# A change to a kernel

A Trainium2 kernel in Tile. Each change is traced through the code before it is run; then its result is given, and at the end why.

## The inputs

From the reference program:

~~~python
kernel_name = 'mk_decoder_postln_d2_seqx_r4_3867a3'
~~~

The reference program's inputs, by name, type and shape:

~~~text
x: float32 [4, 512, 512]
ctx_512: float32 [4, 512, 128]
L0_attn_Wq: float32 [512, 512]
L0_attn_bq: float32 [512]
L0_attn_Wk: float32 [512, 512]
L0_attn_bk: float32 [512]
L0_attn_Wv: float32 [512, 512]
L0_attn_bv: float32 [512]
L0_attn_Wo: float32 [512, 512]
L0_attn_bo: float32 [512]
L0_ffn_w_gate: float32 [2048, 512]
L0_ffn_w_up: float32 [2048, 512]
L0_ffn_w_down: float32 [512, 2048]
L1_attn_Wq: float32 [512, 512]
L1_attn_bq: float32 [512]
L1_attn_Wk: float32 [512, 512]
L1_attn_bk: float32 [512]
L1_attn_Wv: float32 [512, 512]
L1_attn_bv: float32 [512]
L1_attn_Wo: float32 [512, 512]
L1_attn_bo: float32 [512]
L1_xattn_Wq: float32 [128, 128]
L1_xattn_Wk: float32 [128, 128]
L1_xattn_gamma_raw: float32 []
L1_ffn_router_w: float32 [16, 512]
L1_ffn_router_bias: float32 [16]
L1_ffn_Wu: float32 [16, 512, 256]
L1_ffn_Wg: float32 [16, 512, 256]
L1_ffn_Wd: float32 [16, 256, 512]
L1_ffn_Su: float32 [1, 512, 512]
L1_ffn_Sg: float32 [1, 512, 512]
L1_ffn_Sd: float32 [1, 512, 512]
~~~

## The kernel

This version passes the check below. Parts that the changes do not touch are left out, as marked.

~~~python
import math
from contextlib import ExitStack, contextmanager, nullcontext
from itertools import chain, count
import numpy as np
import concourse.bass as bass
import concourse.tile as tile
from concourse import mybir
from concourse.bass import ts
from concourse.masks import make_causal_mask, make_identity
from concourse._compat import with_exitstack
F32 = mybir.dt.float32
BF16 = mybir.dt.bfloat16
U32 = mybir.dt.uint32
AF = mybir.ActivationFunctionType
ALU = mybir.AluOpType
AX = mybir.AxisListType
PSUM = bass.MemoryType.PSUM
P = 128
B, S, D = 4, 512, 512
NT = S // P
NK = D // P
NE = 16
NF = 2048
TOPK = max(1, int(S * 0.3))
NEG = -1e30
LOWEST = -3.4028235e38
LN_EPS = 1e-5
Q_EPS = 1e-5
MAGIC = 12582912.0
ORDER = mybir.DependencyInfo(mybir.DependencyClass.NoSync, mybir.DependencyReason.DATA)
SYNC = mybir.DependencyInfo(mybir.DependencyClass.Sync, mybir.DependencyReason.DATA)
@with_exitstack
def decoder_kernel(ctx: ExitStack, tc: tile.TileContext, a: dict, out: bass.AP):
    nc = tc.nc
    V, A, G, T = nc.vector, nc.scalar, nc.gpsimd, nc.tensor
    const = ctx.enter_context(tc.tile_pool(name="const", bufs=1))
    small = ctx.enter_context(tc.tile_pool(name="small", bufs=4))
    ps = {}
    @contextmanager
    def psum(pairs, tps, mms):
        with tc.tile_pool(name="ps_sc", bufs=pairs, space=PSUM) as sc, tc.tile_pool(
            name="ps_tp", bufs=tps, space=PSUM
        ) as tp, tc.tile_pool(name="ps_mm", bufs=mms, space=PSUM) as mm:
            ps.update(sc=sc, tp=tp, mm=mm)
            yield
    def psum_pair():
        return ps["sc"].tile([P, 2, 512], F32, tag="sc", name="sc")
    def psum_tp(dt=F32, n=4):
        return ps["tp"].tile([P, n, P], dt, tag="tp", name="tp")
    def psum_mm():
        return ps["mm"].tile([P, 512], F32, tag="mm", name="mm")
    ident = const.tile([P, P], F32, tag="ident", name="ident")
    make_identity(nc, ident)
    ident16 = const.tile([P, P], BF16, tag="ident16", name="ident16")
    make_identity(nc, ident16)
    mask16 = const.tile([P, P], BF16, tag="mask16", name="mask16")
    make_causal_mask(nc, mask16, NEG)
    eps_t = const.tile([P, 1], F32, tag="eps", name="eps_t")
    G.memset(eps_t, LN_EPS)
    ones = const.tile([P, P], F32, tag="ones", name="ones")
    G.memset(ones, 1.0)
    had = const.tile([P, P], F32, tag="had", name="had")
    nc.sync.dma_start(had, a["hadamard"])
    iota_i = const.tile([P, NE], mybir.dt.int32, tag="iotai", name="iota_i")
    G.iota(iota_i, pattern=[[1, NE]], base=0, channel_multiplier=0)
    iota = const.tile([P, NE], F32, tag="iota", name="iota")
    V.tensor_copy(iota, iota_i)
    thr = const.tile([P, B * NT], F32, tag="thr", name="thr")
    ctx_parts = [tc.dram_tile([P, B * S], BF16, name=f"ctx_part{k}") for k in range(3)]
    keys = [tc.dram_tile([P, 8, B * S], BF16, name=f"keys{k}") for k in range(2)]
    X = []
    for b in range(B):
        xb = const.tile([P, NT, D], F32, tag=f"x{b}", name=f"x{b}")
        X.append(xb)
    def load_x(b):
        nc.sync.dma_start(
            X[b], a["x"][ts(b, S), :].rearrange("(t p) d -> p t d", p=P)
        )
    def layernorm(b, x=None):
        x = X[b] if x is None else x
        st = small.tile([P, NT, 6], F32, tag="bst", name="bst")
        mv = small.tile([P, NT, 2], F32, tag="bmv", name="bmv")
        for i in range(NT):
            V.bn_stats(st[:, i, :], x[:, i, :])
            V.bn_aggr(mv[:, i, :], st[:, i, :])
        sd = small.tile([P, NT], F32, tag="bsd", name="bsd")
        A.activation(sd, mv[:, :, 1], AF.Sqrt, bias=eps_t)
        rs = small.tile([P, NT], F32, tag="brs", name="brs")
        V.reciprocal(rs, sd)
        for i in range(NT):
            V.tensor_scalar(
                x[:, i, :], x[:, i, :], mv[:, i, 0:1], rs[:, i : i + 1],
                ALU.subtract, ALU.mult,
            )
    def transposed(b, dst, scale=None):
        for i in range(NT):
            tp = psum_tp()
            for c in range(NK):
                T.transpose(tp[:, c, :], X[b][:, i, ts(c, P)], ident)
            if i % 2:
                A.activation(dst[:, :, ts(i, P)], tp, AF.Copy, scale=scale or 1.0)
            elif scale is None:
                V.tensor_copy(dst[:, :, ts(i, P)], tp)
            else:
                V.tensor_scalar(dst[:, :, ts(i, P)], tp, scale, None, ALU.mult)
    def self_attention(pre, first, background=lambda: None):
        HD, NG, NJ = 32, 4, 4
        scale = 1.0 / math.sqrt(HD)
        multiply, transpose = in_order()
        with tc.tile_pool(name=pre + "w", bufs=1) as wp, tc.tile_pool(
            name=pre + "qkv", bufs=2
        ) as qp, tc.tile_pool(name=pre + "o", bufs=2) as po:
            w = {}
            bias = {}
            for k in "qkvo":
                if k in "qk":
                    bias[k] = wp.tile([P, NK], F32, tag="b" + k, name=pre + "b" + k)
                    nc.scalar.dma_start(bias[k], a[f"{pre}_attn_b{k}"])
                else:
                    bias[k] = wp.tile([P, D], F32, tag="b" + k, name=pre + "b" + k)
# ... lines 121 to 123 left out
                w[k] = wp.tile([P, NK, D], F32, tag="w" + k, name=pre + "w" + k)
# ... lines 125 to 127 left out
            pick = wp.tile([P, P], BF16, tag="pick", name="pick")
# ... lines 129 to 131 left out
            PM = []
            late_keys = wp.tile([P, S], F32, tag="late", name="late_keys")
            G.memset(late_keys, 0.0)
            make_causal_mask(nc, late_keys[:, S - P :], NEG)
            VA = []
            for k in range(2):
                t = wp.tile([P, NT, NJ, 32], BF16, tag=f"pm{k}", name=f"pm{k}")
                G.memset(t, 0.0)
                PM.append(t)
                t = wp.tile([P, NT, 4 * NG, HD], F32, tag=f"va{k}", name=f"va{k}")
                VA.append(t)
            XT, Q, K, ST, NM, O, F = {}, {}, {}, {}, {}, {}, {}
            def load(b):
                XT[b] = qp.tile([P, NK, S], F32, tag="xt", name="xt")
                if first:
                    nc.sync.dma_start(
                        XT[b], a["xT"][:, ts(b, S)].rearrange("(c p) t -> p c t", p=P)
                    )
                    load_x(b)
            def turned(b, i):
                if not first:
                    tp = psum_tp()
                    for c in range(NK):
                        transpose(tp[:, c, :], X[b][:, i, ts(c, P)], ident)
                    A.copy(XT[b][:, :, ts(i, P)], tp)
                G.tensor_tensor(X[b][:, i, :], X[b][:, i, :], bias["o"], ALU.add)
            def project(b, f, k):
                xt = XT[b]
                if k == "q" and f == 0:
                    Q[b] = qp.tile([P, NK, S], F32, tag="qT", name="qT")
                    K[b] = qp.tile([P, NK, S], F32, tag="kT", name="kT")
# ... lines 163 to 187 left out
            def maxima(n, i):
                b, g = divmod(n, NG)
                if n not in ST:
                    ST[n] = po.tile([P, NT, NJ], F32, tag="st", name="st")
# ... lines 192 to 201 left out
                for r in range(NJ):
                    e = po.tile([P, m * P], BF16, tag="e", name="e")
# ... lines 204 to 207 left out
            def parts(n):
                st, pm = ST[n], PM[n % 2]
                rest = po.tile([P, NT, NJ], F32, tag="rest", name="rest")
                V.tensor_scalar(pm[:, :, :, 0], st, -1.0, None, ALU.mult)
                V.scalar_tensor_tensor(
                    rest, st, -1.0, pm[:, :, :, 0], ALU.mult, ALU.subtract
                )
                V.tensor_copy(pm[:, :, :, 1], rest)
                V.tensor_tensor(pm[:, :, :, 2], rest, pm[:, :, :, 1], ALU.subtract)
            def least(n):
                tp = psum_tp(BF16)
                for i in range(NT):
                    transpose(
                        tp[:, i, :], PM[n % 2][:, i].rearrange("p j e -> p (j e)"), ident16
                    )
                NM[n] = po.tile([P, S], BF16, tag="nmT", name="nmT")
                A.copy(NM[n], tp.rearrange("p i t -> p (i t)"))
            PR = {}
            def softmax(n, kb):
# ... lines 227 to 229 left out
                p = PR[n, kb] = po.tile(
# ... lines 231 to 247 left out
            def values(n):
                b, g = divmod(n, NG)
                o, t = psum_mm(), psum_tp().rearrange("p n t -> p (n t)")
                for to, left in ((t, None), (o, VA[b % 2])):
# ... lines 252 to 258 left out
                    u = po.tile([P, S], F32, tag="us" if left is None else "u", name="u", bufs=1)
# ... lines 260 to 263 left out
                if g == 0:
                    O[b] = po.tile([P, NG, S], F32, tag="oT", name="oT", bufs=1)
                F[n] = sums, u
            def finish(n):
                b, g = divmod(n, NG)
                sums, u = F.pop(n)
                for i in range(NT):
                    V.reciprocal(sums[:, ts(i, P)], sums[:, ts(i, P)])
                V.tensor_tensor(O[b][:, g, :], u, sums, ALU.mult)
            def output(b):
                x = X[b]
                st = small.tile([P, NT, 6], F32, tag="bst", name="bst")
                mv = small.tile([P, NT, 2], F32, tag="bmv", name="bmv")
# ... lines 277 to 288 left out
                sd = small.tile([P, NT], F32, tag="bsd", name="bsd")
                A.activation(sd, mv[:, :, 1], AF.Sqrt, bias=eps_t)
                rs = small.tile([P, NT], F32, tag="brs", name="brs")
# ... lines 292 to 304 left out
            def begin(n):
                for _, (f, k) in zip(range(n), begun):
                    for _ in project(0, f, k):
                        yield
                    yield
# ... lines 310 to 349 left out
    def in_order():
        last = []
        def pinned(op):
            def call(*args, **kw):
                ins = op(*args, **kw)
                if last:
                    tc.add_manual_dep(ins.ins, last[0].name, ORDER, reason="in_order")
                last[:] = [ins.ins]
            return call
        return pinned(T.matmul), pinned(T.transpose)
    XD, XG, XP = 16, 8, 8
    KPART = (0, 1, 2, 0, 1, 2, 0, 1)
    def split_context(pool):
        for b in range(B):
            ct = pool.tile([P, S], F32, tag="ct", name="ct")
            nc.sync.dma_start(ct, a["ctxT"][:, ts(b, S)])
            G.tensor_scalar(ct, ct, 0.25, None, ALU.mult)
            for k in range(3):
                c = pool.tile([P, S], BF16, tag=f"ct{k}", name=f"ct{k}")
# ... lines 369 to 377 left out
        one = pool.tile([P, S], BF16, tag="ct0", name="ct0")
# ... lines 379 to 389 left out
    def cross_attention(background):
        HD, NG, NJ, NP = XD, XG, 4, XP
        multiply, transpose = in_order()
        with tc.tile_pool(name="ck", bufs=1) as kp, tc.tile_pool(
            name="cx", bufs=2
        ) as xp, tc.tile_pool(name="cpt", bufs=3) as pt, tc.tile_pool(
            name="co", bufs=2
        ) as po:
            zero = kp.tile([P, D], F32, tag="zero", name="zero")
            G.memset(zero, 0.0)
            KS, KL, VA, XL = [], [], [], []
            for k in range(2):
                KS.append(kp.tile([P, NG, S], BF16, tag=f"ks{k}", name=f"ks{k}"))
                KL.append(kp.tile([P, NG, S], BF16, tag=f"kl{k}", name=f"kl{k}"))
                t = kp.tile([P, NT, NG, 32], F32, tag=f"va{k}", name=f"va{k}")
                V.memset(t, 1.0)
                VA.append(t)
            for k in range(3):
                t = kp.tile([P, NT, NJ, 32], BF16, tag=f"xl{k}", name=f"xl{k}")
                V.memset(t, 0.0)
                XL.append(t)
            def load(b):
                nc.sync.dma_start(KS[b % 2], keys[0][:, :, ts(b, S)])
                nc.sync.dma_start(KL[b % 2], keys[1][:, :, ts(b, S)])
                cv = xp.tile([P, NT, P], F32, tag="cv", name="cv")
                nc.sync.dma_start(
                    cv, a["ctx"][ts(b, S), :].rearrange("(t p) d -> p t d", p=P)
                )
                G.tensor_copy(
                    VA[b % 2][:, :, :, :HD], cv.rearrange("p t (g e) -> p t g e", e=HD)
                )
            def mine(n):
                b, g = divmod(n, NG)
                return X[b][:, :, g * NJ * HD : (g + 1) * NJ * HD].rearrange(
                    "p i (j e) -> p i j e", e=HD
                )
            XS, QS, QL, NM = {}, {}, {}, {}
            def split(n):
# ... lines 428 to 430 left out
                xs = XS[n] = xp.tile([P, NT, NJ, NP, HD], BF16, tag="xs", name="xs")
                QS[n] = xp.tile([P, NJ, NT, P], BF16, tag="qs", name="qs", bufs=4)
                rest = xp.tile([P, NT, NJ, HD], F32, tag="rest", name="rest")
# ... lines 434 to 441 left out
            def turn(n, h):
                tp = psum_tp(BF16, 8)
                for k in range(8):
                    j, i = divmod(k, NT)
                    transpose(
                        tp[:, k, :], XS[n][:, i, 2 * h + j].rearrange("p k e -> p (k e)"), ident16
                    )
                A.copy(QS[n][:, 2 * h : 2 * h + 2], tp.rearrange("p (j i) t -> p j i t", i=NT))
            def maxima(n, i, h):
                b, g = divmod(n, NG)
                if i == h == 0:
                    NM[n] = po.tile([P, NT, NJ], F32, tag="nm", name="nm")
# ... lines 454 to 468 left out
            def least(n):
                tp = psum_tp(BF16)
                for i in range(NT):
                    transpose(
                        tp[:, i, :], XL[n % 3][:, i].rearrange("p j e -> p (j e)"), ident16
                    )
                ql = QL[n] = xp.tile([P, NT * P], BF16, tag="ql", name="ql")
                A.copy(ql, tp.rearrange("p i t -> p (i t)"))
            def softmax(n, kb):
                b, g = divmod(n, NG)
                p = pt.tile([P, NJ, S], F32, tag="p", name="p")
# ... lines 480 to 494 left out
            def values(n, kb, o, p):
                b, g = divmod(n, NG)
                for j in range(NJ):
                    multiply(
                        o[32 * j : 32 * (j + 1), :], VA[b % 2][:, kb, g, :], p[:, j, :],
                        start=(kb == 0), stop=(kb == NT - 1),
                    )
            def finish(n, o):
                b, g = divmod(n, NG)
                oT = po.tile([P, S], F32, tag="oT", name="oT")
# ... lines 505 to 510 left out
                ri = small.tile([P, NT, NJ], F32, tag="ri", name="ri")
                V.reciprocal(ri, tv[:, :, :, HD])
                oc = po.tile([P, NT, NJ, HD], F32, tag="oc", name="oc")
# ... lines 514 to 556 left out
    def ternary(pool, stage, name, rows, cols):
        src = a[name].rearrange("(c p) o -> p c o", p=P)
        nc_, step = rows // P, 1024
        q = pool.tile([P, nc_, cols], BF16, tag=name, name=name + "_q")
# ... lines 561 to 565 left out
        def load(p):
            shape = src[:, p[0], p[1]].shape
            w = stage.tile(list(shape), F32, tag="w", name="w")
            nc.sync.dma_start(w, src[:, p[0], p[1]])
            return w
        def steps():
            part = small.tile([P, len(pieces)], F32, tag="wpart", name="wpart")
# ... lines 573 to 577 left out
            tot = small.tile([P, 1], F32, tag="wtot", name="wtot")
# ... lines 579 to 583 left out
            inv = small.tile([P, 1], F32, tag="winv", name="winv")
# ... lines 585 to 591 left out
        mean = pool.tile([P, 1], F32, tag=name + "m", name=name + "_m")
        return q, mean, steps()
    def ffn0(gate, up, down):
        NC, H = NF // P, NF // 2
        c2 = float(np.float32(1.0 / np.sqrt(NF)))
        with tc.tile_pool(name="fx", bufs=2) as xp, tc.tile_pool(
            name="fh", bufs=3
        ) as hp, tc.tile_pool(name="fy", bufs=3) as yp:
            (wg, mg, _), (wu, mu, _), (wd, md, _) = gate, up, down
            pe, dve, act, pool = ({} for _ in range(4))
            def then(order, ins):
                if order:
                    tc.add_manual_dep(ins.ins, order[0].name, ORDER, reason="in_order")
                order[0] = ins.ins
            def v(op, *args):
                then(dve, getattr(V, op)(*args))
            def multiply(*args, **kw):
                then(pe, T.matmul(*args, **kw))
            def transpose(*args):
                then(pe, T.transpose(*args))
            def act_copy(*args):
                then(act, A.copy(*args))
            def act_fn(*args, **kw):
                then(act, A.activation(*args, **kw))
            def g(op, *args):
                then(pool, getattr(G, op)(*args))
            def part(t):
                return X[t // NT][:, t % NT, :]
            state = [{} for _ in range(B * NT)]
            def scales(m, r, c):
                v("tensor_scalar", m, m, c, Q_EPS, ALU.mult, ALU.max)
                v("reciprocal", r, m)
                v("tensor_scalar", r, r, 128.0, c, ALU.mult, ALU.mult)
            def largest(t):
                d = state[t]
                m = small.tile([P, 1], F32, tag="qm", name="qm")
                v("tensor_reduce", m, part(t), AX.X, ALU.max, True)
                d["r"] = small.tile([P, 1], F32, tag="qr", name="qr")
                scales(m, d["r"], 1.0)
                for k, w in (("sg", mg), ("su", mu)):
                    d[k] = small.tile([P, 1], F32, tag=k, name=k)
                    g("tensor_scalar", d[k], m, w, 1.0 / 128.0, ALU.mult, ALU.mult)
            def integers(t):
                d = state[t]
                tq = xp.tile([P, D], F32, tag="t", name="t")
                d["xq"] = xp.tile([P, D], BF16, tag="xq", name="xq")
                v("tensor_scalar", tq, part(t), d["r"], MAGIC, ALU.mult, ALU.add)
                v("tensor_scalar", d["xq"], tq, MAGIC, 127.0, ALU.subtract, ALU.min)
            def turned(t):
                d = state[t]
                tp = psum_tp(BF16)
                for c in range(NK):
                    transpose(tp[:, c, :], d["xq"][:, ts(c, P)], ident16)
                d["xqT"] = xp.tile([P, NK, P], BF16, tag="xqT", name="xqT")
                act_copy(d["xqT"], tp)
            def first(t, f):
                d = state[t]
                d[f] = pp = psum_pair()
                for j, w in enumerate((wg, wu)):
                    for c in range(NK):
                        multiply(
                            pp[:, j, :], d["xqT"][:, c, :], w[:, c, ts(f, 512)],
                            start=(c == 0), stop=(c == NK - 1),
                        )
                d["g"] = hp.tile([P, 512], F32, tag="g", name="g")
                act_fn(d["g"], pp[:, 0, :], AF.Silu, scale=d["sg"])
            def gated(t, f):
                d = state[t]
                d["h", f] = hp.tile([P, 512], F32, tag="h", name="h")
                v(
                    "scalar_tensor_tensor", d["h", f], d[f][:, 1, :], d["su"], d["g"],
                    ALU.mult, ALU.mult,
                )
            def by_feature(t, f):
                d = state[t]
                tp = psum_tp()
                for c in range(4):
                    transpose(tp[:, c, :], d["h", f][:, ts(c, P)], ident)
                d["hT", f] = hp.tile([P, 4, P], F32, tag="hT", name="hT")
                act_copy(d["hT", f], tp)
            def within(t, f):
                d = state[t]
                if f == 0:
                    d["y"] = yp.tile([P, NF], F32, tag="y", name="y")
                    d["z"] = yp.tile([P, NF], F32, tag="z", name="z")
                ph = psum_mm()
                for c in range(4):
                    multiply(ph[:, ts(c, P)], d["hT", f][:, c, :], had, start=True, stop=True)
                act_copy(d["y"][:, ts(f, 512)], ph)
            def level(t, n, half, on):
                d = state[t]
                src, dst = (d["y"], d["z"]) if n % 2 == 0 else (d["z"], d["y"])
                src, dst = (
                    x[:, ts(half, H)].rearrange("p (a s k) -> p a s k", s=2, k=P << n)
                    for x in (src, dst)
                )
                for k, op in enumerate((ALU.add, ALU.subtract)):
                    on("tensor_tensor", dst[:, :, k, :], src[:, :, 0, :], src[:, :, 1, :], op)
            def halves(t):
                y, z = state[t]["y"], state[t]["z"]
                v("tensor_tensor", y[:, :H], z[:, :H], z[:, H:], ALU.add)
                g("tensor_tensor", y[:, H:], z[:, :H], z[:, H:], ALU.subtract)
            def largest2(t):
                d = state[t]
                m = small.tile([P, 1], F32, tag="qm2", name="qm2")
                v("tensor_reduce", m, d["y"], AX.X, ALU.max, True)
                d["r2"] = small.tile([P, 1], F32, tag="qr2", name="qr2")
                scales(m, d["r2"], c2)
                d["sd"] = small.tile([P, 1], F32, tag="sd", name="sd")
                g("tensor_scalar", d["sd"], m, md, 1.0 / 128.0, ALU.mult, ALU.mult)
                act_fn(d["y"], d["y"], AF.Copy, bias=MAGIC, scale=d["r2"])
            def integers2(t):
                d = state[t]
                d["yq"] = hp.tile([P, NF], BF16, tag="yq", name="yq", bufs=2)
                v("tensor_scalar", d["yq"], d["y"], MAGIC, 127.0, ALU.subtract, ALU.min)
            def turned2(t):
                d = state[t]
                d["yqT"] = hp.tile([P, NC, P], BF16, tag="yqT", name="yqT", bufs=2)
                for half in range(2):
                    tp = psum_tp(BF16, 8)
                    for c in range(8):
                        transpose(tp[:, c, :], d["yq"][:, ts(8 * half + c, P)], ident16)
                    act_copy(d["yqT"][:, ts(half, 8), :], tp)
            def last(t):
                d = state[t]
                d["pd"] = psum_mm()
                for c in range(NC):
                    multiply(
                        d["pd"], d["yqT"][:, c, :], wd[:, c, :], start=(c == 0), stop=(c == NC - 1)
                    )
            def residual(t):
                d, x, (b, i) = state[t], part(t), divmod(t, NT)
                v("scalar_tensor_tensor", x, d["pd"], d["sd"], x, ALU.mult, ALU.add)
                if i == 0:
                    d["mv"] = small.tile([P, NT, 2], F32, tag="bmv", name="bmv")
                else:
                    d["mv"] = state[t - 1]["mv"]
                st = small.tile([P, 6], F32, tag="bst1", name="bst1")
                v("bn_stats", st, x)
                v("bn_aggr", d["mv"][:, i, :], st)
                if i == NT - 1:
                    sd = small.tile([P, NT], F32, tag="bsd", name="bsd")
                    act_fn(sd, d["mv"][:, :, 1], AF.Sqrt, bias=eps_t)
                    d["rs"] = sd
            def normalized(t):
                d = state[t]
                rs = small.tile([P, NT], F32, tag="brs", name="brs")
                v("reciprocal", rs, d["rs"])
                for i in range(NT):
                    x = X[t // NT][:, i, :]
                    v(
                        "tensor_scalar", x, x, d["mv"][:, i, 0:1], rs[:, i : i + 1],
                        ALU.subtract, ALU.mult,
                    )
            total = B * NT
            def at(q, behind, work, *args):
                t, f = divmod(q - behind, 4)
                if f == 0 and 0 <= t < total:
                    work(t, *args)
# ... lines 751 to 753 left out
            for q in range(4 * total + 17):
                if q < 4 * total:
                    first(*divmod(q, 4))
                if 1 <= q <= 4 * total:
                    by_feature(*divmod(q - 1, 4))
                if 2 <= q <= 4 * total + 1:
                    within(*divmod(q - 2, 4))
                at(q, -1, turned)
                at(q, 12, turned2)
# ... lines 763 to 773 left out
                at(q, 15, residual)
                t, f = divmod(q - 16, 4)
                if f == 0 and t >= 0 and t % NT == NT - 1:
                    normalized(t)
                if q < 4 * total:
                    gated(*divmod(q, 4))
    class Similarities:
        def __init__(self, pool):
            self.pool, self.b = pool, None
            self.w = []
            for k in "qk":
                w = pool.tile([P, P], F32, tag="sw" + k, name="sw" + k)
                nc.sync.dma_start(w, a[f"L1_xattn_W{k}"])
                self.w.append(w)
        def tile(self, b, i, tag="sim"):
            if self.b != b:
                self.b = b
                cT = self.pool.tile([P, S], F32, tag="scT", name="scT")
                nc.sync.dma_start(cT, a["ctxT"][:, ts(b, S)])
                self.qk = []
                for k in range(2):
                    ps = psum_tp().rearrange("p n t -> p (n t)")
                    T.matmul(ps, self.w[k], cT, start=True, stop=True)
                    t = self.pool.tile([P, S], F32, tag=f"sqk{k}", name=f"sqk{k}")
                    V.tensor_copy(t, ps)
                    self.qk.append(t)
            ps = psum_tp().rearrange("p n t -> p (n t)")
            T.matmul(ps, self.qk[0][:, ts(i, P)], self.qk[1], start=True, stop=True)
            s = self.pool.tile([P, S], F32, tag=tag, name=tag)
            A.activation(s, ps, AF.Copy, scale=float(np.float32(1.0 / (math.sqrt(32.0) * 4))))
            return s
    STEPS = 10
    proved = const.tile([P, B * NT], F32, tag="proved", name="proved")
    def select(sims, b, tiles):
# ... lines 808 to 810 left out
        s = [sims.tile(b, i, f"sim{i}") for i in tiles]
        def tile_(tag, *shape, bufs=1):
            return pool.tile([P, *shape], F32, tag=tag + key, name=tag + key, bufs=bufs)
        yield
        hi, lo = tile_("hi", n), tile_("lo", n)
        for k in range(n):
# ... lines 817 to 823 left out
        def signs(to, bias):
            for k in range(n):
                e = pool.tile([P, S], BF16, tag="junk", name="junk", bufs=2)
                A.activation(
                    e, s[k], AF.Sign, bias=bias[:, k : k + 1], accum_out=to[:, k : k + 1]
                )
        yield
        for step in range(STEPS):
            signs(c, mid)
# ... lines 833 to 836 left out
            G.tensor_tensor(mid, mid, d, ALU.add)
            yield
        G.tensor_scalar(w, w, 1.01, None, ALU.mult)
        G.tensor_tensor(mid, mid, w, ALU.subtract)
        signs(c, mid)
        m8 = tile_("m8", n, 8)
        for k in range(n):
            y = pool.tile([P, S], F32, tag="y", name="y")
            A.activation(y, s[k], AF.Relu, bias=mid[:, k : k + 1])
            V.scalar_tensor_tensor(y, y, -1e30, s[k], ALU.mult, ALU.add)
            V.max(m8[:, k, :], y)
        yield
        G.tensor_scalar(c, c, -0.5, TOPK - 1 - S / 2.0, ALU.mult, ALU.add)
        oh = tile_("oh", n, 8)
# ... lines 851 to 858 left out
        G.tensor_scalar(neg, thr[:, at], -1.0, None, ALU.mult)
        yield
        signs(c, neg)
        G.tensor_scalar(c, c, S - 2.0 * TOPK + 1, None, ALU.add)
# ... lines 863 to 866 left out
        G.tensor_tensor(proved[:, at], c, neg, ALU.mult)
        yield
    def select_again(sims):
        every = small.tile([P, 1], F32, tag="every", name="every")
        V.tensor_reduce(every, proved, AX.X, ALU.min)
        ps_ = psum_mm()
        T.matmul(ps_[:, :1], ones, every, start=True, stop=True)
        many = small.tile([1, 1], mybir.dt.int32, tag="many", name="many")
        V.tensor_copy(many, ps_[:1, :1])
        with tc.If(nc.values_load(many[:1, :1], min_val=0, max_val=P) < P):
            for b in range(B):
                for i in range(NT):
                    s = sims.tile(b, i)
                    for n in range((TOPK - 1) // 8 + 1):
                        m8 = small.tile([P, 8], F32, tag="m8", name="m8")
                        V.max(m8, s)
                        if n < (TOPK - 1) // 8:
                            V.match_replace(s, m8, s, LOWEST)
                    k = (TOPK - 1) % 8
                    V.tensor_copy(thr[:, b * NT + i : b * NT + i + 1], m8[:, k : k + 1])
    def mix_adjacency(b, sims, ap, half, rest):
        adj = ap.tile([P, NT, S], F32, tag="adj", name="adj")
        for i in range(NT):
            s = sims.tile(b, i)
            sg = ap.tile([P, S], F32, tag="sg", name="sg")
# ... lines 892 to 896 left out
        for i in range(NT):
            tp = psum_tp()
            for c in range(NT):
                T.transpose(tp[:, c, :], adj[:, c, ts(i, P)], ident)
            u = ap.tile([P, S], F32, tag="u", name="u")
            V.tensor_tensor(u, tp.rearrange("p c t -> p (c t)"), adj[:, i, :], ALU.add)
            V.tensor_scalar(u, u, half, None, ALU.mult)
            x = X[b][:, i, :]
            V.scalar_tensor_tensor(x, x, rest, u, ALU.mult, ALU.add)
        layernorm(b)
    F = 256
    TT = B * NT
    NB = (2 * B * S + NE * (P - 1)) // P
    NS = 3
    LS = -(-NB // NS)
    NBP = NS * LS
    def experts(xs, ys):
        with tc.tile_pool(name="mx", bufs=1) as xp:
            acc = [
                xp.tile([P, NT, D], F32, tag=f"acc{b}", name=f"acc{b}") for b in range(2)
            ] + X[2:]
            rw = xp.tile([P, NK, NE], F32, tag="rw", name="rw")
            nc.sync.dma_start(rw, a["router_w"].rearrange("(c p) e -> p c e", p=P))
            rb = xp.tile([P, NE], F32, tag="rb", name="rb")
            nc.sync.dma_start(rb, a["router_bias"].partition_broadcast(P))
            swu = xp.tile([P, NK, 2 * F], F32, tag="swu", name="swu")
            nc.sync.dma_start(swu, a["Su"].rearrange("(c p) f -> p c f", p=P))
            swg = xp.tile([P, NK, 2 * F], F32, tag="swg", name="swg")
            nc.sync.dma_start(swg, a["Sg"].rearrange("(c p) f -> p c f", p=P))
            swd = xp.tile([P, 2 * F // P, D], F32, tag="swd", name="swd")
            nc.sync.dma_start(swd, a["Sd"].rearrange("(c p) o -> p c o", p=P))
            ones16 = xp.tile([P, P], BF16, tag="ones16", name="ones16")
            G.memset(ones16, 1.0)
            lower = xp.tile([P, P], BF16, tag="lower", name="lower")
# ... lines 931 to 934 left out
            jidx_i = xp.tile([1, NBP], mybir.dt.int32, tag="jidxi", name="jidx_i")
            G.iota(jidx_i, pattern=[[1, NBP]], base=0, channel_multiplier=0)
            jidx = xp.tile([1, NBP], F32, tag="jidx", name="jidx")
            V.tensor_copy(jidx, jidx_i)
            oh = [xp.tile([P, TT, NE], F32, tag=f"oh{k}", name=f"oh{k}") for k in range(2)]
            sel16 = xp.tile([P, TT, NE], BF16, tag="sel16", name="sel16")
            wt = [xp.tile([P, TT], F32, tag=f"wt{k}", name=f"wt{k}") for k in range(2)]
            xT = []
            def route(b):
                pr = psum_mm()
                for c in range(NK):
                    T.matmul(
                        pr[:NE, :], rw[:, c, :], xT[b][:, c, :], start=(c == 0), stop=(c == NK - 1)
                    )
                lT = xp.tile([NE, S], F32, tag="lT", name="lT", bufs=2)
                A.copy(lT, pr[:NE, :])
                pl = psum_mm()
                lg = xp.tile([P, NT, NE], F32, tag="lg", name="lg", bufs=2)
                for i in range(NT):
                    T.transpose(pl[:, ts(i, NE)], lT[:, ts(i, P)], ident[:NE, :NE])
                V.tensor_copy(lg, pl[:, : NT * NE].rearrange("p (i e) -> p i e", e=NE))
                nm = small.tile([P, NT], F32, tag="rm", name="rm")
                V.tensor_reduce(nm, lg, AX.X, ALU.max)
                ex = xp.tile([P, NT, NE], F32, tag="ex", name="ex", bufs=2)
# ... lines 959 to 965 left out
                for i in range(NT):
                    t = b * NT + i
                    m8 = small.tile([P, 8], F32, tag="rm8", name="rm8")
                    V.max(m8, lg[:, i, :])
                    ix = small.tile([P, 8], U32, tag="rix", name="rix")
                    V.max_index(ix, m8, lg[:, i, :])
                    fx = small.tile([P, 8], F32, tag="rfx", name="rfx")
# ... lines 973 to 979 left out
                for k in range(2):
                    pk = xp.tile([P, NT, NE], F32, tag="pk", name="pk", bufs=2)
                    V.tensor_tensor(pk, oh[k][:, tb, :], ex, ALU.mult)
                    V.tensor_reduce(wt[k][:, tb], pk, AX.X, ALU.add)
                den = small.tile([P, NT], F32, tag="rden", name="rden")
# ... lines 985 to 988 left out
            def shared(b, acc):
                for half in range(2):
                    h = xp.tile([P, F // P, S], F32, tag="sh", name="sh", bufs=2)
                    for f in range(F // P):
                        col = ts(half * (F // P) + f, P)
                        pp = psum_pair()
                        for j, w in enumerate((swu, swg)):
                            for c in range(NK):
                                T.matmul(
                                    pp[:, j, :], w[:, c, col], xT[b][:, c, :],
                                    start=(c == 0), stop=(c == NK - 1),
                                )
                        s = xp.tile([P, S], F32, tag="ss", name="ss", bufs=2)
                        A.activation(s, pp[:, 0, :], AF.Silu)
                        V.tensor_tensor(h[:, f, :], pp[:, 1, :], s, ALU.mult)
                    for k in range(NT // 2):
                        po = psum_pair()
                        for i in range(2):
                            for f in range(F // P):
                                T.matmul(
                                    po[:, i, :], h[:, f, ts(2 * k + i, P)],
                                    swd[:, half * (F // P) + f, :],
                                    start=(f == 0), stop=(f == F // P - 1),
                                )
                        two = slice(2 * k, 2 * k + 2)
                        V.tensor_tensor(
                            acc[:, two, :], po, (acc if half else X[b])[:, two, :], ALU.add
                        )
            with tc.tile_pool(name="sims3", bufs=1) as sp, tc.tile_pool(name="adj", bufs=2) as ap:
                sims = Similarities(sp)
                select_again(sims)
                gam = sp.tile([P, 1], F32, tag="gam", name="gam")
                nc.sync.dma_start(gam, a["gamma"].partition_broadcast(P))
                A.activation(gam, gam, AF.Sigmoid)
                half = sp.tile([P, 1], F32, tag="half", name="half")
                V.tensor_scalar(half, gam, 0.5, None, ALU.mult)
                rest = sp.tile([P, 1], F32, tag="rest", name="rest")
                V.tensor_scalar(rest, gam, -1.0, 2.0, ALU.mult, ALU.add)
                for b in range(B):
                    mix_adjacency(b, sims, ap, half, rest)
                    t = xp.tile([P, NK, S], F32, tag=f"xT{b}", name=f"xT{b}")
                    transposed(b, t)
                    xT.append(t)
                    route(b)
            pc, pn = psum_mm(), psum_mm()
            cnt = pc[:, : TT * NE].rearrange("p (t e) -> p t e", e=NE)
            T.matmul(
# ... lines 1036 to 1048 left out
            nb = xp.tile([P, NE], F32, tag="nb", name="nb")
# ... lines 1050 to 1052 left out
            end = xp.tile([P, NE], F32, tag="end", name="end")
# ... lines 1054 to 1056 left out
            first = xp.tile([P, NE], F32, tag="first", name="first")
            V.tensor_tensor(first, end, nb, ALU.subtract)
            V.tensor_scalar(first, first, float(P), None, ALU.mult)
            row = xp.tile([P, TT, NE], F32, tag="row", name="row")
# ... lines 1061 to 1064 left out
            for k in range(2):
                r = xp.tile([P, TT, NE], F32, tag="prow", name="prow", bufs=2)
                V.tensor_tensor(r, row, oh[k], ALU.mult)
                pf = xp.tile([P, TT], F32, tag=f"pf{k}", name=f"pf{k}")
                V.tensor_reduce(pf, r, AX.X, ALU.add)
                pi = xp.tile([P, TT], U32, tag=f"pi{k}", name=f"pi{k}")
                V.tensor_copy(pi, pf)
                pos.append(pi)
            cmp = acc[1][0:1].rearrange("p i d -> p (i d)")[:, : NBP * NE]
            cmp = cmp.rearrange("p (j e) -> p j e", e=NE)
            V.tensor_tensor(
                cmp, end[0:1, :].unsqueeze(1).to_broadcast([1, NBP, NE]),
                jidx.unsqueeze(2).to_broadcast([1, NBP, NE]), ALU.is_le,
            )
            eb = xp.tile([1, NBP], F32, tag="eb", name="eb")
            V.tensor_reduce(eb, cmp, AX.X, ALU.add)
            V.tensor_scalar(eb, eb, NE - 1.0, None, ALU.min)
            ebi = xp.tile([1, NBP], mybir.dt.int32, tag="ebi", name="ebi")
            V.tensor_copy(ebi, eb)
            new = xp.tile([1, NBP], F32, tag="new", name="new")
            V.tensor_tensor(new[:, 1:], eb[:, 1:], eb[:, : NBP - 1], ALU.not_equal)
            newi = xp.tile([1, NBP], mybir.dt.int32, tag="newi", name="newi")
            V.tensor_copy(newi[:, 1:], new[:, 1:])
            sent = []
            for t in chain(range(2 * NT, TT), range(2 * NT)):
                b, i = divmod(t, NT)
                for k in range(2):
                    d = G.indirect_dma_start(
# ... lines 1093 to 1098 left out
            for b in range(3):
                shared(b, acc[b])
            with tc.tile_pool(name="mw", bufs=1) as wp, tc.tile_pool(name="mh", bufs=3) as hp:
                wug = [wp.tile([P, NK, 2, F], F32, tag=f"wug{s}", name=f"wug{s}") for s in range(NS)]
                wd = [wp.tile([P, F // P, D], F32, tag=f"wd{s}", name=f"wd{s}") for s in range(NS)]
                last = None
                for k in range(LS):
                    for s in range(NS):
                        j = s * LS + k
                        with tc.issue_after(last.ins) if last else nullcontext():
# ... lines 1109 to 1114 left out
                        for q, n in enumerate("ug"):
                            nc.sync.dma_start(
                                wug[s][:, :, q, :],
                                a["W" + n][bass.ds(e, 1)].rearrange("o (c p) f -> p (o c) f", p=P),
                                **kw,
# ... lines 1120 to 1123 left out
                        xb = hp.tile([P, D], F32, tag="xb", name="xb")
                        d = nc.sync.dma_start(xb, xs[ts(j, P), :])
                        for e in sent:
                            tc.add_manual_dep(d.ins, e.ins.name, SYNC, reason="all rows are there")
                        tp = psum_tp()
                        for c in range(NK):
                            T.transpose(tp[:, c, :], xb[:, ts(c, P)], ident)
                        xbT = hp.tile([P, NK, P], F32, tag="xbT", name="xbT")
                        V.tensor_copy(xbT, tp)
                        pp = psum_pair()
                        for c in range(NK):
                            T.matmul(
                                pp[:, 0, :], xbT[:, c, :], wug[s][:, c, :, :].rearrange("p q f -> p (q f)"),
                                start=(c == 0), stop=(c == NK - 1),
                            )
                        sl = hp.tile([P, F], F32, tag="sl", name="sl")
                        A.activation(sl, pp[:, 0, :F], AF.Silu)
                        h = hp.tile([P, F], F32, tag="h", name="h")
                        V.tensor_tensor(h, pp[:, 0, F:], sl, ALU.mult)
                        th = psum_mm()
                        for c in range(F // P):
                            T.transpose(th[:, ts(c, P)], h[:, ts(c, P)], ident)
                        hT = hp.tile([P, F // P, P], F32, tag="hT", name="hT")
                        A.copy(hT, th[:, :F].rearrange("p (c t) -> p c t", t=P))
                        for c in range(F // P):
                            T.matmul(
                                pp[:, 1, :], hT[:, c, :], wd[s][:, c, :],
                                start=(c == 0), stop=(c == F // P - 1),
                            )
                        yb = hp.tile([P, D], F32, tag="yb", name="yb")
                        A.copy(yb, pp[:, 1, :])
                        nc.scalar.dma_start(ys[ts(j, P), :], yb)
                shared(B - 1, acc[B - 1])
                for b in range(B):
                    for i in range(NT):
                        t = b * NT + i
                        for k in range(2):
                            y = hp.tile([P, D], F32, tag="yg", name="yg", bufs=4)
                            G.indirect_dma_start(
                                out=y, out_offset=None, in_=ys,
                                in_offset=bass.IndirectOffsetOnAxis(pos[k][:, t : t + 1], 0),
                            )
                            V.scalar_tensor_tensor(
                                acc[b][:, i, :], y, wt[k][:, t : t + 1], acc[b][:, i, :],
                                ALU.mult, ALU.add,
                            )
                    layernorm(b, acc[b])
                    nc.sync.dma_start(out[b].rearrange("(t p) d -> p t d", p=P), acc[b])
    xs = tc.dram_tile([NBP * P, D], F32, name="xs")
    ys = tc.dram_tile([NBP * P, D], F32, name="ys")
    def selecting(batches, pool, before=()):
        sims = Similarities(pool)
        def alternate(b):
            halves = [select(sims, b, (0, 1)), select(sims, b, (2, 3))]
            while halves:
                for h in list(halves):
                    if next(h, halves) is halves:
                        halves.remove(h)
                    else:
                        yield
        steps = chain(before, chain.from_iterable(alternate(b) for b in batches))
        return steps, lambda: next(steps, None)
    with tc.tile_pool(name="sims", bufs=1) as mp:
        selection, background = selecting((0, 1), mp, split_context(mp))
        with psum(3, 1, 1):
            self_attention("L0", True, background)
            for _ in selection:
                pass
    with tc.tile_pool(name="tern", bufs=1) as qp:
        with tc.tile_pool(name="tst", bufs=2) as sp, psum(3, 1, 1):
# ... lines 1194 to 1197 left out
            def quantize():
                if next(calls) % 2:
                    next(weights, None)
            cross_attention(quantize)
            for _ in weights:
                pass
        with psum(2, 2, 2):
            ffn0(*ffn)
    with tc.tile_pool(name="sims2", bufs=1) as mp:
        selection, background = selecting((2, 3), mp)
        with psum(3, 1, 1):
            self_attention("L1", False, background)
            for _ in selection:
                pass
    with psum(2, 2, 2):
        experts(xs, ys)
def _laid_out(i):
    c = np.ascontiguousarray
# ... lines 1216 to 1238 left out
def kernel(**inputs):
# ... lines 1240 to 1244 left out
    for name, v in arrays.items():
        dt = mybir.dt.from_np(v.dtype)
        aps[name] = nc.dram_tensor(f"in_{name}", v.shape, dt, kind="ExternalInput").ap()
    out = nc.dram_tensor("out_0", (B, S, D), F32, kind="ExternalOutput").ap()
# ... lines 1249 to 1254 left out
~~~

## The check

Each version is built for the chip and then run in the instruction-level simulator with its race detector on. The run must end, and the outputs must be finite and agree with the reference within bounds. A version can fail by a data race, a semaphore race, a deadlock, NaN or inf, wrong values, a read of memory that it has not written, or a refusal by the build. The simulator fills memory that was never written with NaN and refuses most reads of bytes that still belong to an earlier tile. Tile gives a tile its slot at its first write; tiles of one tag take their slots in the order in which the code first writes them, while other ready work may be reordered; a deadlock over slots is found when the kernel is built.

## Change 1, to the kernel above

~~~diff
--- before.py
+++ after.py
@@ -1001,6 +1001,7 @@
                         s = xp.tile([P, S], F32, tag="ss", name="ss", bufs=2)
                         A.activation(s, pp[:, 0, :], AF.Silu)
                         V.tensor_tensor(h[:, f, :], pp[:, 1, :], s, ALU.mult)
+                        yield
                     for k in range(NT // 2):
                         po = psum_pair()
                         for i in range(2):
@@ -1014,6 +1015,7 @@
                         V.tensor_tensor(
                             acc[:, two, :], po, (acc if half else X[b])[:, two, :], ALU.add
                         )
+                        yield
             with tc.tile_pool(name="sims3", bufs=1) as sp, tc.tile_pool(name="adj", bufs=2) as ap:
                 sims = Similarities(sp)
                 select_again(sims)
@@ -1097,7 +1099,8 @@
                         tc.declare_no_dep(d.ins, e.ins, reason="rows of their own")
                     sent.append(d)
             for b in range(3):
-                shared(b, acc[b])
+                for _ in shared(b, acc[b]):
+                    pass
             with tc.tile_pool(name="mw", bufs=1) as wp, tc.tile_pool(name="mh", bufs=3) as hp:
                 wug = [wp.tile([P, NK, 2, F], F32, tag=f"wug{s}", name=f"wug{s}") for s in range(NS)]
                 wd = [wp.tile([P, F // P, D], F32, tag=f"wd{s}", name=f"wd{s}") for s in range(NS)]
@@ -1105,6 +1108,8 @@
                 for k in range(LS):
                     for s in range(NS):
                         j = s * LS + k
+                        if j == NB:
+                            continue
                         with tc.issue_after(last.ins) if last else nullcontext():
                             e = nc.sync.value_load(ebi[0:1, j : j + 1], min_val=0, max_val=NE - 1)
                             kw = {}
@@ -1131,20 +1136,19 @@
                         xbT = hp.tile([P, NK, P], F32, tag="xbT", name="xbT")
                         V.tensor_copy(xbT, tp)
                         pp = psum_pair()
-                        for c in range(NK):
-                            T.matmul(
-                                pp[:, 0, :], xbT[:, c, :], wug[s][:, c, :, :].rearrange("p q f -> p (q f)"),
-                                start=(c == 0), stop=(c == NK - 1),
-                            )
+                        for n in range(2 * F // P):
+                            q, f = divmod(n, F // P)
+                            for c in range(NK):
+                                T.matmul(
+                                    pp[:, 0, ts(n, P)], wug[s][:, c, q, ts(f, P)], xbT[:, c, :],
+                                    start=(c == 0), stop=(c == NK - 1),
+                                )
                         sl = hp.tile([P, F], F32, tag="sl", name="sl")
                         A.activation(sl, pp[:, 0, :F], AF.Silu)
-                        h = hp.tile([P, F], F32, tag="h", name="h")
-                        V.tensor_tensor(h, pp[:, 0, F:], sl, ALU.mult)
-                        th = psum_mm()
-                        for c in range(F // P):
-                            T.transpose(th[:, ts(c, P)], h[:, ts(c, P)], ident)
                         hT = hp.tile([P, F // P, P], F32, tag="hT", name="hT")
-                        A.copy(hT, th[:, :F].rearrange("p (c t) -> p c t", t=P))
+                        V.tensor_tensor(
+                            hT.rearrange("p c t -> p (c t)"), pp[:, 0, F:], sl, ALU.mult
+                        )
                         for c in range(F // P):
                             T.matmul(
                                 pp[:, 1, :], hT[:, c, :], wd[s][:, c, :],
@@ -1153,12 +1157,17 @@
                         yb = hp.tile([P, D], F32, tag="yb", name="yb")
                         A.copy(yb, pp[:, 1, :])
                         nc.scalar.dma_start(ys[ts(j, P), :], yb)
-                shared(B - 1, acc[B - 1])
+                rest = shared(B - 1, acc[B - 1])
                 for b in range(B):
+                    if b == B - 1:
+                        for _ in rest:
+                            pass
                     for i in range(NT):
                         t = b * NT + i
+                        if t % 3 != 2:
+                            next(rest, None)
                         for k in range(2):
-                            y = hp.tile([P, D], F32, tag="yg", name="yg", bufs=4)
+                            y = hp.tile([P, D], F32, tag="yg", name="yg", bufs=8)
                             G.indirect_dma_start(
                                 out=y, out_offset=None, in_=ys,
                                 in_offset=bass.IndirectOffsetOnAxis(pos[k][:, t : t + 1], 0),
~~~

### Trace

1. Hunks in order.
 - `shared` gains a `yield` after each `h[:, f, :]` and one after each `acc[:, two, :]`. Tags `sh`, `ss` and the `sc` pairs are involved.
 - The calls for b = 0..2 become `for _ in shared(...)`.
 - `if j == NB: continue` touches `xs`, `ys`, `ebi` and `newi` at one block.
 - The up/gate product is written feature-major: four column groups of 128 in `pp[:, 0, :]`, with `wug[s]` stationary and `xbT` moving.
 - `h` (tag of `hp`) and `th` (tag `mm`) go. `hT` is written by VectorE directly.
 - `rest = shared(B - 1, ...)` is stepped between the final gathers, and `yg` goes from `bufs=4` to `bufs=8`.

2. Generator conversion. Does every body still run? For b = 0..2 the `for` loop exhausts each generator. The last one yields per half F // P = 2 times and NT // 2 = 2 times, so 8 in all. Calls `next(rest, None)` occur at t = 0, 1, 3, 4, 6, 7, 9, 10, which makes 8 before b = 3. The call at t = 10 runs the final add and stops on its trailing `yield`. At b = 3 `for _ in rest` ends it, and at t = 12, 13, 15 `next` returns None. `acc[3]` is `X[3]`, and all writes by `shared` are traced before the first `acc[3]` accumulation. The name `rest` formerly held a [P, 1] tile, last used by `mix_adjacency` under `sims3`, so the rebinding harms nothing.

3. The skipped block. NB = (4096 + 16·127) // 128 = 6128 // 128 = 47; LS = 16; NBP = 48. j = s·16 + k equals 47 only at k = 15, s = 2, the last trip, so no later trip needs its `last`. Can a token lie in block 47? The sum of ceil(count/128) is at most floor(6128/128) = 47 blocks, numbered 0..46, so no `pos` row should reach 6016. Some of the lines that form `row` are left out. By the count, the unwritten rows of `ys` are not gathered.

4. The new matmul. `2 * F // P` = 4. n = 0, 1 give q = 0 (Wu), f = 0, 1; n = 2, 3 give q = 1 (Wg). Stationary `wug[s][:, c, q, ts(f, P)]` is [128, 128] with a unit step; moving `xbT[:, c, :]` is [128, 128]. The output is [feature, token] at columns 128n. K runs over c = 0..3 on both sides with the same (c p) split. Both operands are F32 in SBUF and the output is F32 in PSUM, all legal.

5. Four groups share one bank. Does `start` of group n + 1 damage group n? By the Trainium skill's PSUM page, first_mm clears bits over the bank and not data. Group n has had its c = 3 add before group n + 1 starts in traced order, and a matmul group needs no bits once complete. At n = 0, c = 0..3 complete columns 0..127; then n = 1 clears bits only. PE matmuls complete in program order. An interleaving would need Tile to reorder matmuls into one bank of one tile, which get queue order; the two `q` loads likely arrive in the order in which the groups use them. This closes.

6. Consumers. `sl` = Silu of columns 0..255, the same Wu half as before. `hT.rearrange("p c t -> p (c t)")` is 256 contiguous elements, and element c·128 + t is g·silu(u) for feature 128c + p, token t. That is exactly what the former transpose gave. VectorE reads one PSUM input and one SBUF input, both from partition 0. The down product takes `hT[:, c, :]` against `wd[s][:, c, :]`, unchanged. The write of `pp[:, 1, :]` goes to the pair's second bank. Padding tokens stay in their own columns, and then in their own rows of `yb`. Values are right.

7. Slots. Is there a slot cycle for `yg`, `ss`, `sh` or `sc`? A gather's slot is released by its `scalar_tensor_tensor`, traced right after it. `sh` has two slots and one half uses one; its reader matmuls precede the next half. PSUM pairs are released by the add. The order between `rest` and the gathers holds no back edge. No deadlock.

8. Space. `yg` grows by 4·2048 = 8192 bytes and `h` frees 3·1024 = 3072, a net of +5120 per partition. Does it fit? While `mh` is open, `const`, `small`, `mx`, `mw` and `mh` are live (`sims3` and `adj` are closed).
 - `const`: four X of 8192 = 32768; `ident`, `ones`, `had` 1536; `ident16`, `mask16` 512; `iotai`, `iota`, `thr`, `proved` 256; `eps` up to 32. Total 35104.
 - `mx`, part one: `acc0`, `acc1` 16384; `rw`, `rb` 320; `swu`, `swg`, `swd` 24576; `ones16`, `lower` 512; `jidxi`, `jidx` 384; `oh0`, `oh1` 2048; `sel16` 512; `wt` 128; `lT` 4096. Subtotal 48960.
 - `mx`, part two: `lg`, `ex`, `pk` 1536; `sh` 2·4096 = 8192; `ss` 4096; four `xT` 32768; `nb`, `end`, `first` 192; `row` 1024; `prow` 2048; `pf`, `pi` 256; `eb`, `ebi`, `new`, `newi` 768. Total 99840.
 - `mw`: `wug` 3·8192 = 24576; `wd` 3·4096 = 12288. Total 36864.
 - `mh`: `xb`, `xbT`, `yb` 3·2048 each = 18432; `sl`, `hT` 3·1024 each = 6144; `yg` 8·2048 = 16384. Total 40960.
 Sum without `small`: 35104 + 99840 + 36864 + 40960 = 212768.

9. Limit. The Trainium skill's SBUF page gives 224 KiB active less 16 KiB of descriptor scratch, about 208 KiB = 212992 bytes. That leaves 224 bytes for `small`. `small` has `bufs=4`: `bst` alone is 96·4 = 384. With the printed tags (`bmv`, `bsd`, `brs`, `ri`, `w...`, `q...`, `r...`, `m8` and others), even unrounded, it is about 1.9 KiB; at 32 bytes each it is about 832·4 = 3328. The total is near 216096, over by about 3.1 KB before any tile in the left-out lines.

10. Does this disagree with the passing code? Before the change: 216096 − 5120 = 210976, which is below 212992 with 2016 bytes spare. The constants agree: the old version fits and the new one does not. The page's "≈" leaves a little doubt, but the excess exceeds any rounding in the sums above.

11. Weighing. The feature-major product, the skip and the interleaved generator hold. The one fault found is capacity: `bufs=8` on `yg` adds more than dropping `h` gives back, in the phase where memory is nearly full. It is met at build, on every schedule. The forecast is a refusal for lack of SBUF space; the remaining doubt is the exact usable limit.

Verdict before the run: the build refuses it (chance of passing: 27 in 100).

### Result

The version was refused by the build.

~~~text
ValueError: Not enough space for pool "mh" with 40 kb per partition, max_allocated=0 in MemoryType.SB. There was 36.6875 kb per partition left
  Pool allocated at kernel.py:1104
  line 1259, in kernel: decoder_kernel(tc, aps, out)
~~~

## Trying a fix

Steps 8 and 9 found this: the message's 40 kb for "mh" is step 8's 40960 bytes. Against 36.6875 kb left, it is 3.3125 kb over. Each `yg` buffer is 2 kb, so two must go, and `bufs=6` still exceeds the original four.

~~~diff
--- before.py
+++ after.py
@@ -1168,5 +1168,5 @@
                             next(rest, None)
                         for k in range(2):
-                            y = hp.tile([P, D], F32, tag="yg", name="yg", bufs=8)
+                            y = hp.tile([P, D], F32, tag="yg", name="yg", bufs=6)
                             G.indirect_dma_start(
                                 out=y, out_offset=None, in_=ys,
~~~

Pool `mh` falls to 36 kb against 36.6875 kb left, so it fits with 0.6875 kb spare; seven buffers would need 38 kb. Each gather is still released by the accumulation traced after it, so six slots bring no cycle. The remaining risk is a second fault hidden by the refusal, in the skipped block, the shared PSUM bank or the stepped generator; steps 3, 5 and 7 make that unlikely. Chance of passing: 87 in 100.

The patched version passed the check.

The run confirms that `mh` fits at 36 kb and that no second fault stopped the check; the patched version was not run on a chip. The patch cures the fault for the check and gives up two of the four `yg` buffers that the change added. Another place to mend: keep `bufs=8` and give `xb` and `yb` two buffers each, which also makes 36 kb but was not run. The skip, the matmul and the stepping were not tested alone.

## Why change 1 failed

The rule that decides is that a pool's slots must fit in what the pools already open leave per partition. The message states it for this pool, and the Trainium skill's SBUF page gives the roughly 208 KiB usable from which the remainder follows. Before the change the pool took 35840 bytes, with 1728 to spare. Dropping `th` frees no SBUF, since it lay in PSUM.

On a chip. The build refuses this version, so no program exists and nothing reaches a chip.

The trace in hindsight. The forecast was right, and steps 8 to 10 decided it. Step 9's "about 832·4 = 3328" for `small` is low: the 24 printed tags at 32-byte rounding, with `bst` 96, `ri` 64 and `wpart` taken as 32, give 864·4 = 3456. That makes 3232 bytes over; the other 160 in the message are not accounted for by the printed lines, and `wpart`'s size and the left-out tiles are not shown. Step 9's "over by about 3.1 KB" should be 3392 bytes, and step 10's "2016 bytes spare" should be 1728. The message's remainder settles the doubt left at "≈" in step 10. Step 7 has the PSUM pairs released by the add, which holds only for the down products of `shared`: its up and gate pairs are released by the multiply into `h`, and a block's pair by the copy into `yb`. Its finding of no deadlock does not change. Step 3 rested partly on left-out lines for `row`, and step 5's arrival order of the loads was a guess. The refusal tested neither; the patched version passed with both lines of code in it, which fits them but does not prove either alone.

To carry over. When a change raises `bufs` on one tag and drops another tag of the same pool, add up the net bytes per partition and compare them with what all pools open at that moment leave, including small rounded tiles, since here 1728 bytes were spare and 5120 were added.
